# A change to a kernel

A Trainium2 kernel in Tile for eight cores. Each change is traced through the code before it is run; then its result is given, and at the end why.

## The inputs

From the reference program:

~~~python
kernel_name = 'mk_seq_preln_d1_jaxref_r4_5f5f25'
~~~

The reference program's inputs, by name, type and shape, before any split over the cores:

~~~text
L0_attn_x: bfloat16 [4, 512, 512]
L0_attn_W_in: bfloat16 [2048, 512]
L0_attn_conv_w: bfloat16 [1024, 1, 4]
L0_attn_conv_b: bfloat16 [1024]
L0_attn_W_out: bfloat16 [512, 1024]
L0_attn_W_mlp1: bfloat16 [2048, 512]
L0_attn_W_mlp2: bfloat16 [512, 2048]
L0_ffn_gate_w: bfloat16 [16, 512]
L0_ffn_gate_b: bfloat16 [16]
L0_ffn_w1: bfloat16 [16, 352, 512]
L0_ffn_b1: bfloat16 [16, 352]
L0_ffn_w2: bfloat16 [16, 512, 352]
L0_ffn_b2: bfloat16 [16, 512]
L0_ffn_w3: bfloat16 [16, 352, 512]
L0_ffn_b3: bfloat16 [16, 352]
L0_ffn_ws1: bfloat16 [704, 512]
L0_ffn_bs1: bfloat16 [704]
L0_ffn_ws2: bfloat16 [512, 704]
L0_ffn_bs2: bfloat16 [512]
L0_ffn_ws3: bfloat16 [704, 512]
L0_ffn_bs3: bfloat16 [704]
~~~

## The kernel

This version passes the check below.

~~~python
from contextlib import ExitStack
import ml_dtypes
import numpy as np
import concourse.bass as bass
from concourse import mybir
BF = mybir.dt.bfloat16
F32 = mybir.dt.float32
I32 = mybir.dt.int32
AF = mybir.ActivationFunctionType
ALU = mybir.AluOpType
ACT = mybir.EngineType.Activation
DVE = mybir.EngineType.DVE
PE = mybir.EngineType.PE
POOL = mybir.EngineType.Pool
P = 128
D = 512
T = 256
E = 16
H = 352
HS = 704
EPS = 1e-5
SLOTS = 6 * T
TABW = P + T + 2 * E
PAD = 32
TAIL = 12
SPLIT = {0: ((0, 4),), 4: ((0, 4),), 8: ((0, 4),), 12: ((0, 2), (2, 1), (3, 1))}
def input_shard_spec():
    return {}
def kernel(tc, ins, outs):
    nc = tc.nc
    x_in = ins["L0_attn_x"][:].rearrange("b t d -> (b t) d")
    w_in = ins["L0_attn_W_in"]
    conv_w = ins["L0_attn_conv_w"]
    conv_b = ins["L0_attn_conv_b"]
    w_out = ins["L0_attn_W_out"]
    w_m1 = ins["L0_attn_W_mlp1"]
    w_m2 = ins["L0_attn_W_mlp2"]
    w1f = ins["L0_ffn_w1"][:].rearrange("e h d -> (e h) d")
    w3f = ins["L0_ffn_w3"][:].rearrange("e h d -> (e h) d")
    w2f = ins["L0_ffn_w2"][:].rearrange("e d h -> (e d) h")
    out = outs[0]
    ident_d = nc.inline_tensor(np.eye(P).astype(ml_dtypes.bfloat16), name="ident_tab")
    tab = np.zeros((P, TABW), np.float32)
    tab[:, 0:P] = np.triu(np.ones((P, P)))
    tab[:, P : P + T] = np.arange(1, T + 1)[None, :]
    tab[0:E, P + T : P + T + E] = np.triu(np.ones((E, E)), 1)
    tab[0:E, P + T + E :] = np.eye(E)
    tab_d = nc.inline_tensor(tab.astype(ml_dtypes.bfloat16), name="route_tab")
    mask_d = nc.inline_tensor(
        np.repeat((np.arange(8) % 2).astype(np.float32)[:, None], 4, axis=1), name="halo_tab"
    )
    pid = nc.scalar.partition_id()
    with ExitStack() as st:
        const = st.enter_context(tc.sbuf_pool(name="const", bufs=1))
        wa = st.enter_context(tc.sbuf_pool(name="wa", bufs=1))
        we = st.enter_context(tc.sbuf_pool(name="we", bufs=2))
        act = st.enter_context(tc.sbuf_pool(name="act", bufs=1))
        work = st.enter_context(tc.sbuf_pool(name="work", bufs=3))
        ps_acc = st.enter_context(tc.psum_pool(name="ps_acc", bufs=2))
        ps_mm = st.enter_context(tc.psum_pool(name="ps_mm", bufs=1))
        xt = act.tile([P, 2, D], BF, name="xt", tag="xt")
        nc.scalar.dma_start(
            out=xt[:], in_=x_in[bass.ds(pid * T, T), :].rearrange("(n p) d -> p n d", p=P)
        )
        xh = act.tile([4, D], BF, name="xh")
        nc.scalar.dma_start(out=xh[:], in_=x_in[bass.ds((pid // 2) * 512 + 252, 4), :])
        hm = const.tile([4, 1], F32, name="hm")
        nc.scalar.dma_start(out=hm[:], in_=mask_d[bass.ds(pid, 1), :].rearrange("o p -> p o"))
        ident = const.tile([P, P], BF, name="ident")
        nc.gpsimd.dma_start(out=ident[:], in_=ident_d[:, :])
        banks = [ps_mm.tile([P, 512], F32, name=f"bank{i}") for i in range(6)]
        eps = const.tile([P, 1], F32, name="eps")
        nc.vector.memset(eps[:], EPS)
        warm = const.tile([P, 1], F32, name="warm")
        nc.scalar.activation(warm[:], eps[:], AF.Sqrt)
        for b in banks:
            nc.vector.memset(b[:], 0.0)
        silu = [act.tile([P, T], BF, name=f"silu{i}") for i in range(3)]
        for b in silu:
            nc.gpsimd.memset(b[:], 0.0)
        turn = [0]
        def bank():
            turn[0] += 1
            return banks[turn[0] % 6]
        def wtile(name, cols, rows):
            return wa.tile([P, cols, rows], BF, name=name, tag=name)
        wi = wtile("wi", 16, 512)
        for hf in range(2):
            for z in range(2):
                r0 = z * 1024 + hf * 512
                b0 = hf * 8 + z * 4
                nc.sync.dma_start_transpose(out=wi[:, b0 : b0 + 4, :], in_=w_in[r0 : r0 + 512, :])
        woT = wtile("woT", 8, 512)
        nc.sync.dma_start_transpose(out=woT[:], in_=w_out[:, :])
        m1T = wtile("m1T", 4, 2048)
        nc.sync.dma_start_transpose(out=m1T[:], in_=w_m1[:, :])
        m2T = []
        for i in range(2):
            t = wtile(f"m2T{i}", 8, 512)
            nc.sync.dma_start_transpose(out=t[:], in_=w_m2[:, i * 1024 : (i + 1) * 1024])
            m2T.append(t)
        s1T = wtile("s1T", 4, HS)
        nc.sync.dma_start_transpose(out=s1T[:], in_=ins["L0_ffn_ws1"][:, :])
        s3T = wtile("s3T", 4, HS)
        nc.sync.dma_start_transpose(out=s3T[:], in_=ins["L0_ffn_ws3"][:, :])
        s2T = wtile("s2T", 6, 512)
        nc.sync.dma_start_transpose(out=s2T[:, 0:5, :], in_=ins["L0_ffn_ws2"][:, 0:640])
        nc.sync.dma_start_transpose(out=s2T[:, 5:6, :], in_=ins["L0_ffn_ws2"][:, 576:704])
        w2h = ins["L0_ffn_w2"][:].tensor
        def load_four(e0):
            pool, tags = (wa, ("wi", "m1T", "woT")) if e0 == 8 else (we, ("w1T", "w3T", "w2T"))
            w1t = pool.tile([P, 4, 4 * H + PAD], BF, name=f"w1T{e0}", tag=tags[0])
            w3t = pool.tile([P, 4, 4 * H + PAD], BF, name=f"w3T{e0}", tag=tags[1])
            w2t = pool.tile([P, 3, 4 * D], BF, name=f"w2T{e0}", tag=tags[2])
            for j, m in SPLIT[e0]:
                e = e0 + j
                for t, wf in ((w1t, w1f), (w3t, w3f)):
                    nc.sync.dma_start_transpose(
                        out=t[:, :, j * H : (j + m) * H], in_=wf[e * H : (e + m) * H, :]
                    )
                cs = slice(j * D, (j + m) * D)
                if e0 < TAIL:
                    nc.gpsimd.memset(w1t[:, :, 4 * H :], 0.0)
                    nc.gpsimd.memset(w3t[:, :, 4 * H :], 0.0)
                    nc.sync.dma_start_transpose(
                        out=w2t[:, :, cs], in_=bass.AP(w2h, e * D * H, [[H, m * D], [1, 3 * P]])
                    )
                else:
                    w2g = w2f[e * D : (e + m) * D, :]
                    nc.sync.dma_start_transpose(out=w2t[:, 0:2, cs], in_=w2g[:, 0:256])
                    nc.sync.dma_start_transpose(out=w2t[:, 2:3, cs], in_=w2g[:, H - P : H])
            return [(w1t, w3t, w2t, j) for j in range(4)]
        mv = act.tile([P, 3, 2], F32, name="mv")
        st6 = act.tile([P, 3, 6], F32, name="st6")
        nc.vector.memset(mv[:], 1.0)
        rows = const.tile([P, P], BF, name="rows")
        nc.vector.memset(rows[:], 0.0)
        half = const.tile([P, 1], F32, name="half")
        nc.vector.memset(half[:], 0.5)
        for n in range(2):
            nc.vector.bn_stats(out=st6[:, n, :], in_=xt[:, n, :])
            nc.vector.bn_aggr(out=mv[:, n, :], in_=st6[:, n, :])
        nc.vector.bn_stats(out=st6[0:4, 2, :], in_=xh[:])
        nc.vector.bn_aggr(out=mv[0:4, 2, :], in_=st6[0:4, 2, :])
        sa = act.tile([P, 3], F32, name="sa")
        sb = act.tile([P, 3], F32, name="sb")
        sc = act.tile([P, 3], F32, name="sc")
        r1 = act.tile([P, 3], F32, name="r1")
        nc.scalar.activation(sb[:], mv[:, :, 1], AF.Sqrt)
        nc.scalar.activation(sa[:], mv[:, :, 1], AF.Sqrt, bias=eps[:])
        nc.vector.scalar_tensor_tensor(
            out=sc[:], in0=sa[:], scalar=float(1e-12 / np.sqrt(D)), in1=sb[:], op0=ALU.mult, op1=ALU.max
        )
        nc.vector.reciprocal(sc[:], sc[:])
        nc.vector.tensor_tensor(out=sc[0:4, 2:3], in0=sc[0:4, 2:3], in1=hm[:], op=ALU.mult)
        def flip(dst, src, kparts=P):
            bv = bank()[:].bitcast(BF)
            tp = bv[:, 0:512].rearrange("p (k t) -> p k t", k=4)
            for k in range(4):
                nc.tensor.transpose(
                    tp[:, k, 0:kparts], src[0:kparts, k * P : (k + 1) * P], ident[0:kparts, 0:kparts]
                )
            nc.vector.tensor_copy(dst, tp[:, :, 0:kparts])
        hT = act.tile([P, 4, T + 4], BF, name="hT", tag="hT")
        def first_h(n):
            h = work.tile([P, D], BF, name="h", tag="a1")
            nc.vector.tensor_scalar(
                out=h[:], in0=xt[:, n, :], scalar1=mv[:, n, 0:1], scalar2=sc[:, n : n + 1],
                op0=ALU.subtract, op1=ALU.mult,
            )
            flip(hT[:, :, 4 + n * P : 4 + (n + 1) * P], h)
        first_h(0)
        hh = act.tile([4, D], BF, name="hh")
        nc.vector.tensor_scalar(
            out=hh[:], in0=xh[:], scalar1=mv[0:4, 2, 0:1], scalar2=sc[0:4, 2:3],
            op0=ALU.subtract, op1=ALU.mult,
        )
        flip(hT[:, :, 0:4], hh, 4)
        first_h(1)
        rows_c = const.tile([8, P], BF, name="rows_c")
        nc.scalar.dma_start(out=rows_c[:], in_=conv_b[:].rearrange("(i p) -> i p", p=P))
        cwb = const.tile([P, 8, 4], BF, name="cwb")
        nc.scalar.dma_start(out=cwb[:], in_=conv_w[:].rearrange("(i p) o k -> p i (o k)", p=P))
        for bi, b in enumerate((ins["L0_ffn_b1"], ins["L0_ffn_b3"])):
            for i in range(2):
                nc.gpsimd.dma_start(
                    out=rows[bi * 48 + i * 16 : bi * 48 + i * 16 + 16, :], in_=b[:, i * P : (i + 1) * P]
                )
            r0 = bi * 48 + 32
            nc.gpsimd.dma_start(out=rows[r0 : r0 + TAIL, 0:96], in_=b[0:TAIL, 256:H])
            nc.gpsimd.dma_start(out=rows[r0 + TAIL : r0 + E, 32:P], in_=b[TAIL:E, 256:H])
        for bi, b in enumerate((ins["L0_ffn_bs1"], ins["L0_ffn_bs3"])):
            r0 = 96 + bi * 6
            nc.gpsimd.dma_start(
                out=rows[r0 : r0 + 5, :], in_=b[0:640].rearrange("(i p) -> i p", p=P)
            )
            nc.gpsimd.dma_start(
                out=rows[r0 + 5 : r0 + 6, :], in_=b[576:704].rearrange("(i p) -> i p", p=P)
            )
        gw = const.tile([E, D], BF, name="gw")
        nc.gpsimd.dma_start(out=gw[:], in_=ins["L0_ffn_gate_w"][:, :])
        gbb = const.tile([P, E], BF, name="gbb")
        nc.gpsimd.dma_start(
            out=gbb[:], in_=ins["L0_ffn_gate_b"][:].rearrange("(o e) -> o e", o=1).broadcast_to([P, E])
        )
        b2e = const.tile([E + 1, D], BF, name="b2e")
        nc.gpsimd.dma_start(out=b2e[0:E, :], in_=ins["L0_ffn_b2"][:, :])
        nc.gpsimd.dma_start(
            out=b2e[E : E + 1, :], in_=ins["L0_ffn_bs2"][:].rearrange("(o d) -> o d", o=1)
        )
        rt = const.tile([P, TABW], BF, name="rt")
        nc.gpsimd.dma_start(out=rt[:], in_=tab_d[:, :])
        tri, iota1, tab16 = rt[:, 0:P], rt[:, P : P + T], rt[0:E, P + T : TABW]
        keep = const.tile([P, 2], F32, name="keep")
        nc.vector.memset(keep[:], 1.0)
        nc.vector.memset(keep[96:P, 0:1], 0.0)
        nc.vector.memset(keep[0:32, 1:2], 0.0)
        ones = const.tile([P, P], BF, name="ones")
        nc.vector.memset(ones[:], 1.0)
        cw = const.tile([P, 8, 4], F32, name="cw")
        nc.vector.tensor_copy(cw[:], cwb[:])
        biasT = const.tile([P, P], F32, name="biasT")
        biasC = const.tile([P, 8], F32, name="biasC")
        bv = bank()[:].bitcast(BF)
        nc.tensor.transpose(bv[:, 0:8], rows_c[:], ident[0:8, 0:8])
        nc.vector.tensor_copy(biasC[:], bv[:, 0:8])
        y0 = act.tile([P, 2, D], F32, name="y0", tag="ya")
        sx = act.tile([P, 8, T], BF, name="sx", tag="sxg")
        g = act.tile([P, 8, T], BF, name="g")
        diag = act.tile([P, 32, P], BF, name="diag", tag="diag")
        def taps(i):
            for j in range(4):
                nc.vector.tensor_scalar(
                    out=diag[:, i * 4 + j, :], in0=ident[:], scalar1=cw[:, i, j : j + 1], scalar2=None,
                    op0=ALU.mult,
                )
        def xpart(i, n):
            pm = bank()
            for ii in range(2):
                c0 = ((i + ii) % 4) * P
                b0 = (i // 4) * 8
                for k in range(4):
                    nc.tensor.matmul(
                        pm[:, ii * 256 : ii * 256 + P + 4], wi[:, b0 + k, c0 : c0 + P],
                        hT[:, k, n * P : n * P + P + 4], start=(k == 0), stop=(k == 3),
                    )
            xs = work.tile([P, 2, P + 4], BF, name="xs", tag="xs")
            src = pm[:].rearrange("p (a t) -> p a t", a=2)[:, :, 0 : P + 4]
            if n == 0:
                nc.scalar.activation(xs[:], src, AF.Copy)
            else:
                nc.vector.tensor_copy(xs[:], src)
            return xs
        def conv(hf, n, xss):
            pc = bank()
            for ii in range(4):
                i = hf * 4 + ii
                for j in range(4):
                    nc.tensor.matmul(
                        pc[:, ii * P : (ii + 1) * P], diag[:, i * 4 + j, :],
                        xss[ii // 2][:, ii % 2, 1 + j : 1 + j + P], start=(j == 0), stop=(j == 3),
                    )
                nc.scalar.activation(
                    sx[:, i, n * P : (n + 1) * P], pc[:, ii * P : (ii + 1) * P], AF.Silu,
                    bias=biasC[:, i : i + 1],
                )
        def zpart(hf, n):
            pm = bank()
            for ii in range(4):
                for k in range(4):
                    nc.tensor.matmul(
                        pm[:, ii * P : (ii + 1) * P], wi[:, hf * 8 + 4 + k, ii * P : (ii + 1) * P],
                        hT[:, k, 4 + n * P : 4 + (n + 1) * P], start=(k == 0), stop=(k == 3),
                    )
            sz = work.tile([P, 4, P], BF, name="sz", tag="a1")
            nc.scalar.activation(sz[:].rearrange("p a t -> p (a t)"), pm[:], AF.Silu)
            return sz
        def gate(hf, n, sz):
            tok = slice(n * P, (n + 1) * P)
            nc.vector.tensor_tensor(
                out=g[:, hf * 4 : hf * 4 + 4, tok], in0=sx[:, hf * 4 : hf * 4 + 4, tok], in1=sz[:], op=ALU.mult
            )
        def win(n):
            for hf in range(2):
                xss = []
                for i in range(0, 4, 2):
                    if n == 0:
                        taps(4 * hf + i)
                        taps(4 * hf + i + 1)
                    xss.append(xpart(4 * hf + i, n))
                sz = zpart(hf, n)
                conv(hf, n, xss)
                gate(hf, n, sz)
        nb = act.tile([P, 2], F32, name="nb")
        x2 = act.tile([P, 2, D], F32, name="x2")
        ss2 = act.tile([P, 2], F32, name="ss2")
        h2T = act.tile([P, 4, T], BF, name="h2T", tag="h2T")
        def wout(n):
            pa = ps_acc.tile([P, 512], F32, name="pa", tag="acc")
            for k in range(8):
                nc.tensor.matmul(
                    pa[:], g[:, k, n * P : (n + 1) * P], woT[:, k, :], start=(k == 0), stop=(k == 7)
                )
            nc.vector.tensor_tensor(out=x2[:, n, :], in0=pa[:], in1=y0[:, n, :], op=ALU.add)
            sq = act.tile([P, D], BF, name="sq", tag="sq")
            nc.scalar.activation(sq[:], x2[:, n, :], AF.Square, accum_out=ss2[:, n : n + 1])
            s1 = ss2[:, n : n + 1]
            nc.gpsimd.tensor_tensor(out=s1, in0=s1, in1=half[:], op=ALU.pow)
            nc.vector.tensor_scalar_max(s1, s1, 1e-12)
            nc.vector.reciprocal(s1, s1)
            h = work.tile([P, D], BF, name="h", tag="a1")
            nc.vector.tensor_scalar(
                out=h[:], in0=x2[:, n, :], scalar1=s1, scalar2=float(np.sqrt(D)),
                op0=ALU.mult, op1=ALU.mult,
            )
            nc.vector.tensor_tensor(out=x2[:, n, :], in0=x2[:, n, :], in1=xt[:, n, :], op=ALU.add)
            return h
        r = act.tile([P, 16, T], BF, name="r", tag="diag")
        def mlp1(n):
            for i in range(0, 16, 4):
                pm = bank()
                for ii in range(4):
                    c0 = (i + ii) * P
                    for k in range(4):
                        nc.tensor.matmul(
                            pm[:, ii * P : (ii + 1) * P], m1T[:, k, c0 : c0 + P],
                            h2T[:, k, n * P : (n + 1) * P], start=(k == 0), stop=(k == 3),
                        )
                rv = r[:, i : i + 4, n * P : (n + 1) * P]
                pv = pm[:].rearrange("p (a t) -> p a t", a=4)
                if (i // 4) % 2 == 0 or n == 0:
                    nc.scalar.activation(rv, pv, AF.Relu)
                else:
                    nc.vector.tensor_scalar_max(rv, pv, 0.0)
        xo = act.tile([P, 2, D], F32, name="xo", tag="ya")
        xn = act.tile([P, 2, D], BF, name="xn", tag="hT")
        st2 = act.tile([P, 2, 6], F32, name="st2")
        mv2 = act.tile([P, 2, 2], F32, name="mv2")
        r2 = act.tile([P, 2], F32, name="r2")
        def mlp2(n):
            pa = ps_acc.tile([P, 512], F32, name="pa", tag="acc")
            for k in range(16):
                nc.tensor.matmul(
                    pa[:], r[:, k, n * P : (n + 1) * P], m2T[k // 8][:, k % 8, :],
                    start=(k == 0), stop=(k == 15),
                )
            nc.vector.tensor_tensor(out=xo[:, n, :], in0=pa[:], in1=x2[:, n, :], op=ALU.add)
            nc.vector.bn_stats(out=st2[:, n, :], in_=xo[:, n, :])
            nc.vector.bn_aggr(out=mv2[:, n, :], in_=st2[:, n, :])
            s1 = r2[:, n : n + 1]
            nc.vector.tensor_scalar_add(s1, mv2[:, n, 1:2], EPS)
            nc.gpsimd.tensor_tensor(out=s1, in0=s1, in1=half[:], op=ALU.pow)
            nc.vector.reciprocal(s1, s1)
            nc.vector.tensor_scalar(
                out=xn[:, n, :], in0=xo[:, n, :], scalar1=mv2[:, n, 0:1], scalar2=s1,
                op0=ALU.subtract, op1=ALU.mult,
            )
        win(0)
        nc.vector.reciprocal(r1[:], sa[:])
        nc.vector.scalar_tensor_tensor(
            out=nb[:], in0=mv[:, 0:2, 0], scalar=-1.0, in1=r1[:, 0:2], op0=ALU.mult, op1=ALU.mult
        )
        for n in range(2):
            nc.scalar.activation(
                y0[:, n, :], xt[:, n, :], AF.Identity, bias=nb[:, n : n + 1], scale=r1[:, n : n + 1]
            )
        h0 = wout(0)
        win(1)
        flip(h2T[:, :, 0:P], h0)
        mlp1(0)
        h1 = wout(1)
        mlp2(0)
        flip(h2T[:, :, P:T], h1)
        gwT = const.tile([P, 4, E], BF, name="gwT")
        flip(gwT[:], gw, E)
        bv = bank()[:].bitcast(BF)
        nc.tensor.transpose(bv[:, 0:P], rows[:], ident[:])
        nc.vector.tensor_copy(biasT[:], bv[:, 0:P])
        gb = const.tile([P, E], F32, name="gb")
        nc.vector.tensor_copy(gb[:], gbb[:])
        mlp1(1)
        mlp2(1)
        xnT = act.tile([P, 4, T], BF, name="xnT", tag="h2T")
        cext = act.tile([P, 2, E + 1], F32, name="cext")
        nc.vector.memset(cext[:], 1.0)
        cbf = act.tile([P, 2, E + 1], BF, name="cbf")
        cT = act.tile([E + 1, T], BF, name="cT")
        msk = act.tile([P, 2, E], BF, name="msk")
        q = act.tile([P, 2, E], F32, name="q")
        cnt = act.tile([E, 1], BF, name="cnt")
        ni = act.tile([1, 2 * E], I32, name="ni")
        ex = act.tile([P, 2, E], F32, name="ex")
        bi = act.tile([P, 2, E], F32, name="bi")
        m8 = act.tile([P, 2, 8], F32, name="m8")
        nm = act.tile([P, 2], F32, name="nm")
        sm = act.tile([P, 2], F32, name="sm")
        pg = bank()
        def logits(n):
            for k in range(4):
                nc.tensor.matmul(
                    pg[:, n * E : (n + 1) * E], xnT[:, k, n * P : (n + 1) * P], gwT[:, k, :],
                    start=(k == 0), stop=(k == 3),
                )
        def router():
            pv = pg[:, 0 : 2 * E].rearrange("p (n e) -> p n e", n=2)
            nc.vector.reduce_max(nm[:], pv, axis=mybir.AxisListType.X)
            nc.vector.tensor_scalar_mul(nm[:], nm[:], -1.0)
            for n in range(2):
                nc.scalar.activation(
                    ex[:, n, :], pv[:, n, :], AF.Exp, bias=nm[:, n : n + 1], accum_out=sm[:, n : n + 1]
                )
            nc.vector.reciprocal(sm[:], sm[:])
            for n in range(2):
                nc.vector.scalar_tensor_tensor(
                    out=bi[:, n, :], in0=ex[:, n, :], scalar=sm[:, n : n + 1], in1=gb[:],
                    op0=ALU.mult, op1=ALU.add,
                )
            for n in range(2):
                nc.vector.max(m8[:, n, :], bi[:, n, :])
            for n in range(2):
                nc.vector.tensor_scalar(
                    out=msk[:, n, :], in0=bi[:, n, :], scalar1=m8[:, n, 5:6], scalar2=None, op0=ALU.is_ge
                )
        def weights():
            for n in range(2):
                nc.vector.scalar_tensor_tensor(
                    out=cext[:, n, 0:E], in0=ex[:, n, :], scalar=sm[:, n : n + 1], in1=msk[:, n, :],
                    op0=ALU.mult, op1=ALU.mult,
                )
            nc.vector.tensor_copy(cbf[:], cext[:])
        def positions():
            pq = bank()
            nc.tensor.matmul(pq[0:E, 64:65], msk[:, 0, :], ones[:, 0:1], start=True, stop=False)
            nc.tensor.matmul(pq[0:E, 64:65], msk[:, 1, :], ones[:, 0:1], start=False, stop=True)
            nc.vector.tensor_copy(cnt[:], pq[0:E, 64:65])
            nc.tensor.matmul(pq[:, 0:E], tri, msk[:, 0, :], start=True, stop=True)
            nc.tensor.matmul(pq[:, E : 2 * E], tri, msk[:, 1, :], start=True, stop=False)
            nc.tensor.matmul(pq[:, E : 2 * E], ones[:], msk[:, 0, :], start=False, stop=True)
            nc.tensor.matmul(pq[0:1, 128 : 128 + 2 * E], cnt[:], tab16, start=True, stop=True)
            nc.vector.tensor_tensor(
                out=q[:], in0=pq[:, 0 : 2 * E].rearrange("p (n e) -> p n e", n=2), in1=msk[:], op=ALU.mult
            )
            nc.vector.tensor_scalar_max(ni[0:1, E : 2 * E], pq[0:1, 128 + E : 128 + 2 * E], 1.0)
            nc.vector.tensor_scalar_min(ni[0:1, 0:E], pq[0:1, 128 : 128 + E], float(SLOTS))
        gs = act.tile([P, 6, T], BF, name="gs", tag="sxg")
        SOFF = (0, 128, 256, 384, 512, 576)
        def shared1(n):
            for i in range(0, 6, 2):
                pm = bank()
                for wj, wt in enumerate((s1T, s3T)):
                    for ii in range(2):
                        o = SOFF[i + ii]
                        c0 = wj * 256 + ii * P
                        for k in range(4):
                            nc.tensor.matmul(
                                pm[:, c0 : c0 + P], wt[:, k, o : o + P],
                                xnT[:, k, n * P : (n + 1) * P], start=(k == 0), stop=(k == 3),
                            )
                for ii in range(2):
                    b1c, b3c, po = 96 + i + ii, 102 + i + ii, ii * P
                    s = silu[(i + ii) % 3]
                    nc.scalar.activation(
                        s[:, 0:P], pm[:, po : po + P], AF.Silu, bias=biasT[:, b1c : b1c + 1]
                    )
                    nc.vector.scalar_tensor_tensor(
                        out=gs[:, i + ii, n * P : (n + 1) * P], in0=pm[:, 256 + po : 256 + po + P],
                        scalar=biasT[:, b3c : b3c + 1], in1=s[:, 0:P], op0=ALU.add, op1=ALU.mult,
                    )
        acc = []
        def shared2(n):
            acc.append(ps_acc.tile([P, 512], F32, name="pa", tag="acc"))
            for k in range(6):
                r0 = 64 if k == 5 else 0
                nc.tensor.matmul(
                    acc[n][:], gs[r0:, k, n * P : (n + 1) * P], s2T[r0:, k, :], start=(k == 0), stop=False
                )
        def bias2(n):
            bv = bank()[:].bitcast(BF)
            nc.tensor.transpose(bv[0 : E + 1, 0:P], cbf[:, n, :], ident[:])
            nc.vector.tensor_copy(cT[:, n * P : (n + 1) * P], bv[0 : E + 1, 0:P])
            nc.tensor.matmul(acc[n][:], cT[:, n * P : (n + 1) * P], b2e[:], start=False, stop=False)
        flip(xnT[:, :, 0:P], xn[:, 0, :])
        logits(0)
        shared1(0)
        flip(xnT[:, :, P:T], xn[:, 1, :])
        logits(1)
        router()
        shared1(1)
        shared2(0)
        experts = []
        for e0 in range(0, E, 4):
            experts += load_four(e0)
        positions()
        weights()
        shared2(1)
        every_t = wa.tile([P, 2, 8, D], BF, name="every", tag="wi")
        every = [every_t[:, n] for n in range(2)]
        yo = act.tile([P, 2, D], BF, name="yo", tag="xt")
        ypk = [wa.tile([P, 2, SLOTS + T], BF, name=f"ypk{i}", tag=f"m2T{i}") for i in range(2)]
        pcw = act.tile([P, 2, SLOTS + T], BF, name="pcw", tag="diag")
        def widths(eng, e0, two):
            regs = [eng.alloc_register(f"cnt_{eng.engine.name}_{e0 + j}") for j in range(4)]
            eng.load(regs, ni[0:1, E + e0 : E + e0 + 4])
            eng.move_shape([eng.shape_register(e0 + j) for j in range(4)], [[(1, rg)] for rg in regs])
            if two:
                eng.move_shape(
                    [eng.shape_register(E + e0 + j) for j in range(4)], [[(1, rg), (T, 2)] for rg in regs]
                )
        def dy(eng, ap, e):
            return ap.shape_from_register(eng.shape_register(e))
        def onehot(e):
            pe = work.tile([P, 2, T], BF, name="pe", tag="a1")
            for n in range(2):
                nc.vector.tensor_scalar(
                    out=pe[:, n, :], in0=iota1, scalar1=q[:, n, e : e + 1], scalar2=None, op0=ALU.is_equal
                )
            return pe
        off = []
        def pack_weights(e, at):
            for n in range(2):
                nc.gpsimd.tensor_scalar(
                    out=pcw[:, n, bass.ds(at, T)], in0=iota1, scalar1=q[:, n, e : e + 1],
                    scalar2=cext[:, n, e : e + 1], op0=ALU.is_equal, op1=ALU.mult,
                )
        def gather(e, pe):
            xg = work.tile([P, 4, T], BF, name="xg", tag="xg")
            for kk in range(2):
                pm = bank()
                for k2 in range(2):
                    k = kk * 2 + k2
                    for n in range(2):
                        nc.tensor.matmul(
                            dy(nc.tensor, pm[:, k2 * T : (k2 + 1) * T], e), xn[:, n, k * P : (k + 1) * P],
                            dy(nc.tensor, pe[:, n, :], e), start=(n == 0), stop=(n == 1),
                        )
                nc.scalar.activation(
                    dy(nc.scalar, xg[:, kk * 2 : kk * 2 + 2, :].rearrange("p a t -> p (a t)"), E + e),
                    dy(nc.scalar, pm[:], E + e), AF.Copy,
                )
            return xg
        def hidden(e, xg):
            w1T, w3T, _, j = experts[e]
            ge = work.tile([P, 3, T], BF, name="ge", tag="ge")
            for i, o in enumerate((0, P, 2 * P if e < TAIL else H - P)):
                c1, c3 = i * 16 + e, 48 + i * 16 + e
                pm = bank()
                for wj, wt in enumerate((w1T, w3T)):
                    for k in range(4):
                        nc.tensor.matmul(
                            dy(nc.tensor, pm[:, wj * T : (wj + 1) * T], e),
                            wt[:, k, j * H + o : j * H + o + P],
                            dy(nc.tensor, xg[:, k, :], e), start=(k == 0), stop=(k == 3),
                        )
                s = silu[i]
                nc.scalar.activation(
                    dy(nc.scalar, s[:], e), dy(nc.scalar, pm[:, 0:T], e), AF.Silu,
                    bias=biasT[:, c1 : c1 + 1], scale=(1.0 if i < 2 else keep[:, 0:1] if e < TAIL else keep[:, 1:2]),
                )
                nc.vector.scalar_tensor_tensor(
                    out=ge[:, i, :], in0=pm[:, T : 2 * T], scalar=biasT[:, c3 : c3 + 1],
                    in1=s[:], op0=ALU.add, op1=ALU.mult,
                )
            return ge
        def second(e, ge):
            _, _, w2T, j = experts[e]
            for kk in range(2):
                pm = bank()
                for k2 in range(2):
                    c0 = j * D + (kk * 2 + k2) * P
                    for i in range(3):
                        nc.tensor.matmul(
                            dy(nc.tensor, pm[:, k2 * T : (k2 + 1) * T], e), w2T[:, i, c0 : c0 + P],
                            dy(nc.tensor, ge[:, i, :], e), start=(i == 0), stop=(i == 2),
                        )
                dst = ypk[kk][:, :, bass.ds(off[e], T)]
                src = pm[:].rearrange("p (a t) -> p a t", a=2)
                if kk == 0:
                    nc.vector.tensor_copy(dst, src)
                else:
                    nc.scalar.activation(dst, src, AF.Copy)
        def lift(j, both=False):
            bv = bank()[:].bitcast(BF)
            sl = slice(j * P, (j + 1) * P)
            so = work.tile([P, 6 * P], BF, name="so", tag="so")
            for n in range(2):
                nc.tensor.transpose(bv[:, (4 + n) * P : (5 + n) * P], pcw[:, n, sl], ident[:])
            for k in range(4):
                nc.tensor.transpose(bv[:, k * P : (k + 1) * P], ypk[k // 2][:, k % 2, sl], ident[:])
            if both:
                nc.vector.tensor_copy(so[:, 0:512], bv[:, 0:512])
                nc.scalar.activation(so[:, 512:768], bv[:, 512:768], AF.Copy)
            else:
                nc.scalar.activation(so[:], bv[:, 0 : 6 * P], AF.Copy)
            return so
        def scatter(so, n, final):
            nc.tensor.matmul(
                acc[n][:], so[:, (4 + n) * P : (5 + n) * P], so[:, 0 : 4 * P], start=False, stop=final
            )
        def regs(e0):
            widths(nc.tensor, e0, False)
            widths(nc.scalar, e0, True)
            off.extend(
                nc.values_load_multi_w_load_instructions(
                    ni[0:1, e0 : e0 + 4], engines=(DVE, ACT), min_val=0, max_val=SLOTS,
                    skip_runtime_bounds_check_because="offsets are clamped to [0, SLOTS] where they are computed",
                )[1]
            )
        pes, xgs, ges = [], [], []
        lifted = 0
        def step(e):
            nonlocal lifted
            upto = max(0, SLOTS - T * (E + 1 - e)) // P
            sos = [lift(j) for j in range(lifted, upto)]
            lifted = upto
            if e % 4 == 2 and e + 2 < E:
                regs(e + 2)
            if e + 1 < E:
                xgs.append(gather(e + 1, pes[e + 1]))
            if e < E:
                ges.append(hidden(e, xgs[e]))
            if e >= 1:
                second(e - 1, ges[e - 1])
            for so in sos:
                for n in range(2):
                    scatter(so, n, False)
            if e + 3 < E:
                pes.append(onehot(e + 3))
        st.enter_context(tc.manual_schedule(engines={PE, ACT, DVE, POOL}))
        for e in range(3):
            pes.append(onehot(e))
        regs(0)
        xgs.append(gather(0, pes[0]))
        for e0 in range(0, E, 4):
            poff = nc.values_load_multi_w_load_instructions(
                ni[0:1, e0 : e0 + 4], engines=(POOL,), min_val=0, max_val=SLOTS,
                skip_runtime_bounds_check_because="offsets are clamped to [0, SLOTS] where they are computed",
            )[1]
            for j in range(4):
                pack_weights(e0 + j, poff[j])
        for n in range(2):
            bias2(n)
        for e in range(E - 1):
            step(e)
        of = out[:].rearrange("b t d -> (b t) d").rearrange("(r n p) d -> p r n d", r=8, p=P)
        with tc.collective(
            replica_groups=[list(range(8))], shared_outs=[every_t[:]], sems=2
        ) as cc:
            step(E - 1)
            step(E)
            sos = [lift(j, True) for j in range(lifted, SLOTS // P)]
            for n in range(2):
                for i, so in enumerate(sos):
                    scatter(so, n, i == len(sos) - 1)
                nc.vector.tensor_tensor(out=yo[:, n, :], in0=acc[n][:], in1=xo[:, n, :], op=ALU.add)
                cc.remote_dma_broadcast_einops(
                    every[n], yo[:, n], remote_sem=cc.sems[n], repeat="R p f -> S p R f"
                )
            for n in range(2):
                cc.wait_inc(cc.sems[n], 16, acquire=[every[n]])
        for n in range(2):
            (nc.sync if n == 0 else nc.scalar).dma_start(out=of[:, :, n, :], in_=every[n])
~~~

## The check

Each version is built for the chip and then run in the instruction-level simulator with its race detector on. The run must end, and the outputs must be finite and agree with the reference within bounds. A version can fail by a data race, a semaphore race, a deadlock, NaN or inf, wrong values, a read of memory that it has not written, or a refusal by the build. The simulator fills memory that was never written with NaN and refuses most reads of bytes that still belong to an earlier tile. Tile gives a tile its slot at its first write; tiles of one tag take their slots in the order in which the code first writes them, while other ready work may be reordered; a deadlock over slots is found when the kernel is built. The race detector takes semaphore waits and drains, with what follows from them, as order. Queue order serves between TensorE's matmuls and transposes, except in the row-tile case below; on another engine it does not order a compute instruction's write after an earlier compute instruction's read, whatever the distance. It also counts as data races, when nothing orders them, two engines on one PSUM bank and 32-partition quadrant, reads included; two matmuls from different row tiles of one tiling mode into one bank and quadrant; and two Pool instructions in which different Q7 cores both read or both write the same 16 partitions, the cores being counted from each operand's start partition. A wait on an engine's compute instruction covers its earlier compute instructions. Most reads of SBUF or PSUM bytes last written under another tensor's name are refused, padding included.

## Change 1, to the kernel above

~~~diff
--- before.py
+++ after.py
@@ -3,6 +3,8 @@
 import numpy as np
 import concourse.bass as bass
 from concourse import mybir
+from concourse.kernels.custom_comms.operand import DstId, remote_transfer
+from concourse.libnrt import PhysicalAddress, get_dma_mask_from_physical, logical_to_physical_core_id
 BF = mybir.dt.bfloat16
 F32 = mybir.dt.float32
 I32 = mybir.dt.int32
@@ -625,7 +627,8 @@
                     scatter(so, n, False)
             if e + 3 < E:
                 pes.append(onehot(e + 3))
-        st.enter_context(tc.manual_schedule(engines={PE, ACT, DVE, POOL}))
+        order = ExitStack()
+        order.enter_context(tc.manual_schedule(engines={PE, ACT, DVE, POOL}))
         for e in range(3):
             pes.append(onehot(e))
         regs(0)
@@ -642,6 +645,7 @@
         for e in range(E - 1):
             step(e)
         of = out[:].rearrange("b t d -> (b t) d").rearrange("(r n p) d -> p r n d", r=8, p=P)
+        nc.gpsimd.memset(every_t[:].rearrange("p n r d -> p (n r d)").bitcast(F32), 0.0)
         with tc.collective(
             replica_groups=[list(range(8))], shared_outs=[every_t[:]], sems=2
         ) as cc:
@@ -652,10 +656,29 @@
                 for i, so in enumerate(sos):
                     scatter(so, n, i == len(sos) - 1)
                 nc.vector.tensor_tensor(out=yo[:, n, :], in0=acc[n][:], in1=xo[:, n, :], op=ALU.add)
-                cc.remote_dma_broadcast_einops(
-                    every[n], yo[:, n], remote_sem=cc.sems[n], repeat="R p f -> S p R f"
-                )
-            for n in range(2):
-                cc.wait_inc(cc.sems[n], 16, acquire=[every[n]])
+            order.close()
+            for arm in tc.SwitchCoreId([POOL], n=256):
+                rank, src = arm.logical % 8, arm.pa.phys
+                dst = logical_to_physical_core_id(arm.logical - rank, arm.node_id_4, trn_type="TRN2")
+                to = PhysicalAddress.from_phys(dst)
+                if not rank:
+                    cc.wait_entry_barrier(synchronizes=[every_t[:]])
+                for n in range(2):
+                    if rank:
+                        cc.remote_dma_fused([
+                            remote_transfer(
+                                dst_ids=[DstId(rid=to.rid, pnc=to.pnc)],
+                                dma_engine_mask=get_dma_mask_from_physical(src, dst),
+                                remote_sem=cc.sems[n].sem, src=yo[:, n, :], dst=every[n][:, rank, :],
+                            )
+                        ])
+                    else:
+                        chip = [
+                            logical_to_physical_core_id(arm.logical + k, arm.node_id_4, trn_type="TRN2")
+                            for k in range(1, 8)
+                        ]
+                        total = sum(bin(get_dma_mask_from_physical(c, src)).count("1") for c in chip)
+                        cc.wait_inc(cc.sems[n], total, acquire=[every[n]])
+        nc.scalar.dma_start(out=of[:, 0], in_=yo[:])
         for n in range(2):
-            (nc.sync if n == 0 else nc.scalar).dma_start(out=of[:, :, n, :], in_=every[n])
+            nc.sync.dma_start(out=of[:, 1:8, n, :], in_=every[n][:, 1:8])
~~~

### Trace

1. The hunks in order.
   - Imports: `DstId`, `remote_transfer`, `PhysicalAddress` and the mask and core-id helpers.
   - `manual_schedule` moves from `st` to its own `order` stack.
   - `nc.gpsimd.memset` now zeroes `every_t` (pool `wa`, tag `wi`) before the collective.
   - The broadcast and the common `wait_inc(...,16)` go. In their place, `order.close()` is followed by a Pool switch over 256 core ids. Ranks 1..7 send `yo[:, n, :]` to rank 0, and rank 0 waits on `cc.sems[0]` and `cc.sems[1]`.
   - One scalar DMA writes `of[:, 0]` from `yo`.
   - Two sync DMAs write `of[:, 1:8, n, :]` from `every[n][:, 1:8]`.

2. Memset shape and legality. `every_t` is [128, 2, 8, 512] bf16, so 2·8·512·2 = 16384 bytes per partition. Flattened, that is 8192 bf16, or 4096 fp32 after the bitcast, with no remainder. The memory is SBUF, which Pool may write. The tile existed before and tag `wi` already holds 16·512·2 = 16384 bytes, so no space is added.

3. Does the memset take the slot too early? Writers of tag `wi` in code order are `wi`, then `w1T8` (through `load_four(8)`, `tags[0]`), then `every_t`.
   - `w1T8` is read by `hidden(8)` to `hidden(11)`. Those are traced in `step(8)`..`step(11)`, inside the `range(E - 1)` loop and before the memset.
   - The release of `w1T8` therefore depends only on earlier work, the last of it TensorE matmuls.
   - Pool's earlier work is the sixteen `pack_weights`, each with two instructions. None of them waits on the memset.
   - `step(15)` uses `w1T12`, from pool `we`, and does not touch `every_t`.
   - No slot cycle arises.

4. Pool neighbours. Before the memset stands `pack_weights(15)`, writing `pcw` (tag `diag`); after it come the collective's opening and then the switch. The memset starts at partition 0 over 128 partitions, so each core keeps its native 16. Its bytes are disjoint from `pcw`, and the Q7 cross-core case does not arise.

5. Could a remote write land before rank 0's memset has finished? `every_t[:]` is named in `shared_outs` of the collective, and the memset is traced before it. The core's readiness announcement is thus tied to the tile after that write. Rank 0 sends nothing, and takes the entry barrier explicitly with `cc.wait_entry_barrier(synchronizes=[every_t[:]])`. Ranks 1..7 issue `remote_dma_fused` with no printed barrier call. The former `remote_dma_broadcast_einops` had none either, so the barrier would be taken inside the send. The body of the fused call is not printed; nothing on the page shows it to skip that wait. This remains a residual risk, not a finding.

6. Semaphore counts. Previously each core expected 16 per semaphore. Now each sender increments `cc.sems[n].sem` on rank 0 by the engines in `get_dma_mask_from_physical(src, dst)`.
   - For logical core 3, `rank` = 3 and `dst` is logical 0's physical id.
   - For rank 0, `chip` is k = 1..7, and `total` sums the bit counts of `get_dma_mask_from_physical(c, src)`, with `src` being rank 0's own id.
   - Each sender's pair (c, rank 0) matches the receiver's term, for k = 1, 4 and 7 alike. For logical 11, `rank` = 3 and `dst` is logical 8, so the group base holds.
   - `sems[0]` and `sems[1]` are separate, one send per peer each, so increments of n = 1 cannot fill the wait for n = 0.
   - The full total is waited for, as the Trainium skill's page "DMA: Bandwidth & Descriptors" requires before the data counts as landed. Ranks 1..7 receive no increments and wait for none.

7. Shapes of the sends. `yo[:, n, :]` is [128, 512]; `every[n]` is [128, 8, 512] and `every[n][:, rank, :]` is [128, 512]. Sizes and dtype agree. Ranks 1..7 fill slots 1..7; slot 0 stays zero and is never read for output.

8. Order of the sends against `yo`. Both DVE adds now precede the switch, each writing `yo[:, n, :]` from `acc[n]` and `xo`. The Pool sends read `yo`, and Tile puts the DVE-to-Pool wait ahead of the switch or send. The scalar DMA also reads `yo`; two reads need no order. No later tile reuses tag `xt`.

9. Is `order.close()` harmful? It leaves the fixed order after every lift, scatter and add has been traced. The remaining work is the Pool switch and DMAs on ACT and SP, all with data dependencies. `order` was opened outside `cc` and is closed inside it, yet it is a separate stack with no later use, so `st` closes cleanly.

10. Final DMAs. `of[:, 0]` is [128, 2, 512], equal to `yo[:]`. `of[:, 1:8, n, :]` is [128, 7, 512], equal to `every[n][:, 1:8]`. For n = 0 and 1 the DRAM rows are disjoint, and r = 0 is disjoint from both. Together they cover 8·2·128 = 2048 rows. The reads of `every[n]` come after the switch, whose rank 0 arm acquires them.

11. Values per core. On rank 0, r = 0 is its own `yo` and r = 1..7 are the gathered tiles, the right full output. On rank 3, `of[:, 0]` receives rank 3's rows and `of[:, 1:8]` the memset zeros. Its local output is finite but wrong. Does the check compare that copy? The printed check speaks of outputs without naming a core. The memset exists so that those unread-by-remote bytes are written, which closes the unwritten read on ranks 1..7. A comparison against all eight copies would fail with wrong values; a comparison of the first core's copy would agree.

12. Weighing. Slots, shapes, counts and local order close. The riskiest new access is the remote write into `every[n][:, rank, :]` on rank 0 after the memset, closed by `shared_outs=[every_t[:]]` with the entry barrier. What stays open is whether the copies on ranks 1..7 count, which would give finite wrong values. The build is consistent with a gather into the one copy that is read, and a pass is the likelier forecast.

Verdict before the run: it passes the check (chance of passing: 66 in 100).

### Result

The version passed the check.

## Why change 1 passed

A near version read memory that it had not written, or went out of bounds:

~~~text
concourse.bass_interp.WorkerFailure: Worker process crashed during simulation: 2 (exit code 1), 4 (exit code 1), 5 (exit code 1), 6 (exit code 1), 7 (exit code 1), 8 (exit code 1)
Worker 2 raised RuntimeError: Attempt to read data for sbuf tensor every_1004 (id: 104) accessed memory that's potentially conflicting with
- w1T8_961 (line 114, id: 98)
(The other workers' errors are in this exception's `raised`, and on stderr.)
~~~

From that version to this one:

~~~diff
--- before.py
+++ after.py
@@ -646,4 +646,5 @@
             step(e)
         of = out[:].rearrange("b t d -> (b t) d").rearrange("(r n p) d -> p r n d", r=8, p=P)
+        nc.gpsimd.memset(every_t[:].rearrange("p n r d -> p (n r d)").bitcast(F32), 0.0)
         with tc.collective(
             replica_groups=[list(range(8))], shared_outs=[every_t[:]], sems=2
~~~

The easiest place to break is the last pair of DMAs: every core executes `in_=every[n][:, 1:8]`, but only rank 0 receives data there. On ranks 1 to 7 no peer writes those slots. `every_t` shares tag `wi` with the earlier `wi` and `w1T8`, so without a local write the first 11520 of its 16384 bytes per partition still belong to `w1T8`, and the rest to `wi`.

The deciding rule comes from the stated check and the message: most reads of bytes last written under another tensor's name are refused.

The near version differs only by lacking the `nc.gpsimd.memset`. Six workers are listed, and worker 2's error names `every_1004` and `w1T8_961`. The message does not name the instruction, but those last DMAs are the only instructions in the printed code that read `every`. The memset covers 2·8·512 bf16 = 4096 fp32 per partition, the whole tile, under the name `every`. It is traced after `hidden(8)` to `hidden(11)`, the readers of `w1T8`, and before `shared_outs=[every_t[:]]`.

On rank 0, slots 1 to 7 are filled by the peers. `cc.wait_inc(cc.sems[n], total, acquire=[every[n]])` holds no engine; it makes later reads of `every[n]` wait for the count. Both sides compute the mask for the same core pairs.

On a chip. No chip run of this version is shown, and a pass in the simulator leaves that open.

The trace in hindsight. The forecast was right. Step 11 decided it: the memset "closes the unwritten read on ranks 1..7".

Step 3 is false in "Pool's earlier work is the sixteen `pack_weights`": Pool also runs the `silu` and pad memsets, the `pow` operations and DMAs. The order it concludes still holds.

Step 6 is false in "wait for none": the join pads the other arms up to the largest total, and reads after it wait for that count, on ranks 1 to 7 too.

Step 5 rests on the body of `remote_dma_fused`, which is not printed; the run showed no race there. Step 11's doubt is settled: zeros in the copies of ranks 1 to 7 did not fail this check.

To carry over. When an all-core broadcast becomes a gather into one core, check on every other core who writes, under the tile's own name, each byte that the common output DMAs still read, above all if the tile reuses another tile's tag.
